# A change to a kernel

A Trainium2 kernel in raw Bass. Each change is traced through the code before it is run; then its result is given, and at the end why.

## The inputs

From the reference program:

~~~python
kernel_name = 'mk_xattn_seq_d1_seqx_r2_d3dc25'
_drawn_inputs = setup_inputs
def setup_inputs(seed: int=0):
    np.random.seed(seed)
    _w = jnp.asarray
    def _rec_inputs():
        import jax
        import jax.numpy as jnp
        _rk = jax.random.key(seed)
        x = -0.0003929 + 0.9999 * jax.random.normal(jax.random.fold_in(_rk, 1), (8, 512, 1024), jnp.float32)
        _lenS = 512 - jax.random.randint(jax.random.fold_in(_rk, 7), (8,), 0, max(1, 512 // 4) + 1, jnp.int32)
        _lenS2 = 512 - jax.random.randint(jax.random.fold_in(_rk, 8), (8,), 0, max(1, 512 // 4) + 1, jnp.int32)
        _ctx_2048P = jax.random.normal(jax.random.fold_in(_rk, 11), (8, 16, 1024), jnp.float32)
        _ctx_2048c = jax.random.dirichlet(jax.random.fold_in(_rk, 511), 0.3 * jnp.ones((16,), jnp.float32), (8, 512))
        _ctx_2048t = jnp.einsum('bsk,bkd->bsd', _ctx_2048c, _ctx_2048P)
        _ctx_2048t = _ctx_2048t * jax.lax.rsqrt(jnp.mean(jnp.square(_ctx_2048t)) + 1e-12) * 0.953939
        ctx_2048 = 2.81802e-05 + 1.00001 * (_ctx_2048t + 0.3 * jax.random.normal(jax.random.fold_in(_rk, 611), (8, 512, 1024), jnp.float32))
        return (x, ctx_2048)
    x, ctx_2048 = _rec_inputs()
    def _L0_xattn_setup():
        import jax, jax.numpy as jnp
        import numpy as np
        B, C1, C2, N = (8, 512, 512, 1024)
        D = C2 // 8
        key = jax.random.key(seed)
        ks = jax.random.split(key, 8)
        s1 = 1.0 / np.sqrt(C1)
        s2 = 1.0 / np.sqrt(C2)
        return {'x1': jax.random.normal(ks[0], (B, C1, N), jnp.float32), 'x2': jax.random.normal(ks[1], (B, C2, N), jnp.float32), 'Wq': jax.random.uniform(ks[2], (D, C1), jnp.float32, -s1, s1), 'bq': jax.random.uniform(ks[3], (D,), jnp.float32, -s1, s1), 'Wk': jax.random.uniform(ks[4], (D, C2), jnp.float32, -s2, s2), 'bk': jax.random.uniform(ks[5], (D,), jnp.float32, -s2, s2), 'Wv': jax.random.uniform(ks[6], (C1, C2), jnp.float32, -s2, s2), 'bv': jax.random.uniform(ks[7], (C1,), jnp.float32, -s2, s2)}
    _L0_xattn_all = _L0_xattn_setup()
    _L0_xattn_in = {k: v for k, v in _L0_xattn_all.items() if k in ('Wq', 'bq', 'Wk', 'bk', 'Wv', 'bv')}
    del _L0_xattn_all
    return {'x': x, 'ctx_2048': ctx_2048, 'L0_xattn_Wq': _L0_xattn_in['Wq'], 'L0_xattn_bq': _L0_xattn_in['bq'], 'L0_xattn_Wk': _L0_xattn_in['Wk'], 'L0_xattn_bk': _L0_xattn_in['bk'], 'L0_xattn_Wv': _L0_xattn_in['Wv'], 'L0_xattn_bv': _L0_xattn_in['bv']}
def setup_inputs(seed=0):
    import zlib
    import numpy as np
    out = dict(_drawn_inputs(seed))
    spreads = {}
    factors = {'L0_xattn_bq': 2.746, 'L0_xattn_bk': 8.0}
    for name, (base, spread) in spreads.items():
        noise = np.random.default_rng([zlib.crc32(name.encode()), seed]).standard_normal(out[name].shape)
        drawn = base * np.exp(spread * noise) if base else spread * noise
        out[name] = jnp.asarray(drawn.astype(out[name].dtype))
    for name, factor in factors.items():
        out[name] = (out[name] * factor).astype(out[name].dtype)
    return out
~~~

## The kernel

This version passes the check below. Lines that stand in the diff are not repeated here, as marked.

~~~python
from contextlib import ExitStack
import concourse.bass as bass
from concourse import mybir
F32 = mybir.dt.float32
F32R = mybir.dt.float32r
ACT = mybir.ActivationFunctionType
ALU = mybir.AluOpType
AX_X = mybir.AxisListType.X
B, C, N, D = 8, 512, 1024, 64
P = 128
KT = C // P
CT = C // P
MT = N // P
HALVES = 2
NH = N // HALVES
NT = NH // P
ST = HALVES * NT
OG = HALVES * CT
ACC = MT + OG
OUTS = 4
FREE = 2
def build(nc, x1_d, x2_d, wq_d, bq_d, wk_d, bk_d, wv_d, bv_d, out_d):
    with ExitStack() as ctx:
        def sb(name, shape, dt):
            return ctx.enter_context(nc.sbuf_tensor(name, shape, dt))
        def psum(name, shape):
            return ctx.enter_context(nc.psum_tensor(name, shape, F32))
        def sem(name):
            return ctx.enter_context(nc.semaphore(name))
        x1 = sb("x1", [P, 2 * KT * N], F32)
        x2 = sb("x2", [P, 2, N], F32)
        xs_hi = sb("xs_hi", [P, KT, N], F32R)
        xs_lo = sb("xs_lo", [P, KT, N], F32R)
        vt_hi = sb("vt_hi", [P, MT, C], F32R)
        vt_lo = sb("vt_lo", [P, MT, C], F32R)
        probs = sb("probs", [P, NT, N], F32)
        pt_hi = sb("pt_hi", [P, MT, NH], F32R)
        pt_lo = sb("pt_lo", [P, MT, NH], F32R)
        q_st = sb("q_st", [P, N], F32R)
        k_hh = sb("k_hh", [P, N], F32R)
        k_ll = sb("k_ll", [P, N], F32R)
        cross = sb("cross", [D, N], F32)
        full = sb("full", [D, N], F32)
        o_sb = sb("o_sb", [P, OUTS, NH], F32)
        wv_hi = sb("wv_hi", [P, KT, C], F32R)
        wv_lo = sb("wv_lo", [P, KT, C], F32R)
        wq_s = sb("wq_s", [P, KT, P], F32R)
        wk_s = sb("wk_s", [P, KT, P], F32R)
        ident = sb("ident", [P, P], F32)
        bias_q = sb("bias_q", [D, 1], F32)
        bias_k = sb("bias_k", [D, 1], F32)
        bias_v = sb("bias_v", [P, CT], F32)
        negmax = sb("negmax", [P, ST], F32)
        rowsum = sb("rowsum", [P, ST], F32)
        inv = sb("inv", [P, ST], F32)
# ... lines 56 to 82 stand in the diff
        s_qlo = sem("s_qlo")
        s_khi = sem("s_khi")
        s_klo = sem("s_klo")
        s_s = sem("s_s")
        s_max = sem("s_max")
        s_exp = sem("s_exp")
        s_inv = sem("s_inv")
        s_norm = sem("s_norm")
        s_t = sem("s_t")
        s_thi = sem("s_thi")
        s_tlo = sem("s_tlo")
        s_v = sem("s_v")
        s_vhi = sem("s_vhi")
        s_o = sem("s_o")
        s_acc = sem("s_acc")
        block = ctx.enter_context(nc.Block())
# ... lines 99 to 104 stand in the diff
                sp.dma_start(x2[:, k % 2, :], x2_d[b, k * P:(k + 1) * P, :]).then_inc(s_x2[k % 2], 16)
            def store(b, h, c):
                g = h * CT + c
                sp.wait_ge(s_acc, b * ACC + FREE + MT + g + 1)
                sp.dma_start(out_d[b, c * P:(c + 1) * P, h * NH:(h + 1) * NH],
                             o_sb[:, g % OUTS, :]).then_inc(s_out[g % OUTS], 16)
            def batch(b, last):
# ... lines 112 to 144 stand in the diff
            for i in range(OUTS):
# ... lines 146 to 193 stand in the diff
                act.wait_ge(s_v, b * MT + m + 1)
                copy(vt_hi[:, m, :], acc_ps[:, m % 2, :]).then_inc(s_vhi, 1)
            def t_hi(b, h, m):
                act.wait_ge(s_t, b * 2 * MT + h * MT + m + 1)
# ... lines 198 to 242 stand in the diff
        @block.vector
# ... lines 244 to 267 stand in the diff
                nc.vector.reciprocal(inv[:, t:t + 1], rowsum[:, t:t + 1]).then_inc(s_inv, 1)
                dve.wait_ge(s_inv, b * ST + t + 1)
                nc.vector.tensor_scalar(probs[:, t % NT, :], probs[:, t % NT, :], inv[:, t:t + 1], None,
                                        ALU.mult).then_inc(s_norm, 1)
            def v_lo(b, m):
                dve.wait_ge(s_vhi, b * MT + m + 1)
                sub(vt_lo[:, m, :], acc_ps[:, m % 2, :], vt_hi[:, m, :]).then_inc(s_acc, 1)
            def t_lo(b, h, m):
                dve.wait_ge(s_thi, b * 2 * MT + h * MT + m + 1)
                sub(pt_lo[:, m, :], t_ps[:, m % 2, :], pt_hi[:, m, :]).then_inc(s_tlo, 1)
            def out(b, h, c):
                g = h * CT + c
                dve.wait_ge(s_o, b * OG + g + 1)
                dve.wait_ge(s_out[g % OUTS], (b * HALVES + h + 1) * 16)
                nc.vector.scalar_tensor_tensor(
                    out=o_sb[:, g % OUTS, :], in0=acc_ps[:, g % 2, :], scalar=bias_v[:, c:c + 1],
# ... lines 284 to 307 stand in the diff
                out(b, 0, 3)
# ... lines 309 to 373 stand in the diff
                if t == 0:
                    pe.wait_ge(s_qsum, b + 1)
                    pe.wait_ge(s_qlo, b + 1)
                    pe.wait_ge(s_klo, b * 2 + 2)
                elif t == 1:
# ... lines 379 to 388 stand in the diff
                pe.wait_ge(s_tlo, b * 2 * MT + h * MT + m + 1)
                for i in range(NT):
# ... lines 391 to 404 stand in the diff
                if m == 0:
                    pe.wait_ge(s_acc, b * ACC + MT + g + 1)
                if c == 0:
                    if h == 0 and m == MT - 1:
                        pe.wait_ge(s_acc, b * ACC + FREE + MT)
                    pe.wait_ge(s_tlo, b * 2 * MT + FREE + h * MT + m + 1)
                cols = slice(c * P, (c + 1) * P)
                for v, p in ((vt_hi, pt_hi), (vt_hi, pt_lo), (vt_lo, pt_hi)):
                    mm = nc.tensor.matmul(acc_ps[:, g % 2, :], v[:, m, cols], p[:, m, :],
                                          start=(m == 0 and v is vt_hi and p is pt_hi),
                                          stop=(m == MT - 1 and v is vt_lo))
                if m == MT - 1:
# ... lines 417 to 436 stand in the diff
                            scores_here(b, NT + 2 * c + m // 4)
# ... lines 438 to 443 stand in the diff
                    for m in range(MT):
                        if not last:
                            if c == 1 and m == 0:
                                k_next(nb)
# ... lines 448 to 463 stand in the diff
_INS = ["x", "ctx_2048", "L0_xattn_Wq", "L0_xattn_bq", "L0_xattn_Wk", "L0_xattn_bk", "L0_xattn_Wv", "L0_xattn_bv"]
def kernel(**inputs):
    import numpy as _np
    import concourse.bacc as _bacc
    from concourse import mybir as _mybir
    from concourse.bass_utils import run_bass_kernel_spmd as _run
    nc = _bacc.Bacc("TRN2", target_bir_lowering=False, num_devices=1)
    arrays, args = {}, []
    for name in _INS:
        a = _np.asarray(inputs[name])
        if a.ndim == 2:
            a = a.T
        if name == "L0_xattn_bv":
            a = a.reshape(CT, P).T.reshape(C)
        a = _np.ascontiguousarray(a)
        arrays[f"in_{name}_dram"] = a
        args.append(nc.dram_tensor(f"in_{name}_dram", a.shape, _mybir.dt.from_np(a.dtype), kind="ExternalInput").ap())
    out = nc.dram_tensor("out_dram", (B, C, N), F32, kind="ExternalOutput").ap()
    build(nc, *args, out)
    r = _run(nc, [arrays], core_ids=[0])
    return r.results[0]["out_dram"]
~~~

## The check

Each version is built for the chip and then run in the instruction-level simulator with its race detector on. The run must end, and the outputs must be finite and agree with the reference within bounds. A version can fail by a data race, a semaphore race, a deadlock, NaN or inf, wrong values, a read of memory that it has not written, or a refusal by the build. The simulator fills memory that was never written with NaN and refuses most reads of bytes that still belong to an earlier tile.

## Change 1, to the kernel above

~~~diff
--- before.py
+++ after.py
@@ -56,27 +56,35 @@
         wv_raw = probs[:, 0:2, :].rearrange("p a (k c) -> p (a k) c", c=C)
         wq_raw = probs[:, 2, 0:KT * D].rearrange("p (k d) -> p k d", d=D)
         wk_raw = probs[:, 2, KT * D:2 * KT * D].rearrange("p (k d) -> p k d", d=D)
-        x0_hi = vt_hi[:].rearrange("p (k a) c -> p k (a c)", k=KT)
-        x0_lo = vt_lo[:].rearrange("p (k a) c -> p k (a c)", k=KT)
+        x0_hi = pt_hi[:].rearrange("p (k a) n -> p k (a n)", k=KT)
+        x0_lo = pt_lo[:].rearrange("p (k a) n -> p k (a n)", k=KT)
         acc_ps = psum("acc_ps", [P, 2, NH])
         s_ps = psum("s_ps", [P, 2, 2, NH])
         t_ps = psum("t_ps", [P, 2, NH])
-        s_w = sem("s_w")
-        s_wv = sem("s_wv")
+        s_wk = sem("s_wk")
+        s_wq = sem("s_wq")
+        s_wv = [sem(f"s_wv_{k}") for k in range(KT)]
+        s_x20 = [sem(f"s_x20_{k}") for k in range(KT)]
         s_x1 = [sem(f"s_x1_{k}") for k in range(KT)]
         s_x2 = [sem(f"s_x2_{i}") for i in range(2)]
         s_out = [sem(f"s_out_{i}") for i in range(OUTS)]
         s_id0 = sem("s_id0")
         s_id = sem("s_id")
-        s_whi = sem("s_whi")
-        s_wlo = sem("s_wlo")
-        s_x0hi = sem("s_x0hi")
-        s_x0lo = sem("s_x0lo")
-        s_xhi = sem("s_xhi")
-        s_xlo = sem("s_xlo")
+        s_wkhi = sem("s_wkhi")
+        s_wklo = sem("s_wklo")
+        s_wqhi = sem("s_wqhi")
+        s_wqlo = sem("s_wqlo")
+        s_wvhi = sem("s_wvhi")
+        s_wvlo = sem("s_wvlo")
+        s_x1hi = sem("s_x1hi")
+        s_x1lo_e = sem("s_x1lo_e")
+        s_x1lo_o = sem("s_x1lo_o")
+        s_x2hi = sem("s_x2hi")
+        s_x2lo = sem("s_x2lo")
         s_q = sem("s_q")
         s_k = sem("s_k")
-        s_cross = sem("s_cross")
+        s_qcross = sem("s_qcross")
+        s_kcross = sem("s_kcross")
         s_qsum = sem("s_qsum")
         s_ksum = sem("s_ksum")
         s_qhi = sem("s_qhi")
@@ -99,6 +107,8 @@
         def x1_tile(b, k, lo=0, n=N):
             at = (b % 2) * (KT * N) + (k * N + lo)
             return x1[:, bass.ds(at, n)]
+        def x2_raw0(k):
+            return x1_tile(1, k)
         @block.sync
         def _(sp):
             def load_x2(b, k):
@@ -112,33 +122,31 @@
                 if not last:
                     nb = b + 1
                     sp.wait_ge(s_acc, b * ACC + FREE)
+                    sp.wait_ge(s_x2lo, b * KT + KT)
                     for k in range(KT):
                         sp.dma_start(x1_tile(nb, k),
                                      x1_d[nb, k * P:(k + 1) * P, :]).then_inc(s_x1[k], 16)
                     for k in range(2):
-                        sp.wait_ge(s_xlo, b * 2 * KT + 3 + k)
                         load_x2(nb, k)
                 for h in range(HALVES):
                     for c in range(CT):
                         store(b, h, c)
                         if not last and h == 0 and c in (1, 2):
-                            sp.wait_ge(s_xlo, b * 2 * KT + 2 * KT + c)
+                            sp.wait_ge(s_x2lo, b * KT + KT + c)
                             load_x2(nb, 1 + c)
-            for k in range(2):
+            sp.dma_start(wk_raw, wk_d.rearrange("(k p) d -> p k d", p=P)).then_inc(s_wk, 16)
+            for k in range(KT):
+                rows = slice(k * P, (k + 1) * P)
+                sp.dma_start(x2_raw0(k), x2_d[0, rows, :]).then_inc(s_x20[k], 16)
+                sp.dma_start(wv_raw[:, k, :], wv_d[rows, :]).then_inc(s_wv[k], 16)
+                if k == 0:
+                    sp.dma_start(bias_k[:], bk_d.rearrange("(d a) -> d a", a=1)).then_inc(s_wk, 16)
+            for k in range(KT):
                 sp.dma_start(x1_tile(0, k), x1_d[0, k * P:(k + 1) * P, :]).then_inc(s_x1[k], 16)
-            sp.dma_start(wq_raw, wq_d.rearrange("(k p) d -> p k d", p=P)).then_inc(s_w, 16)
-            sp.dma_start(wk_raw, wk_d.rearrange("(k p) d -> p k d", p=P)).then_inc(s_w, 16)
-            sp.dma_start(bias_q[:], bq_d.rearrange("(d a) -> d a", a=1)).then_inc(s_w, 16)
-            sp.dma_start(bias_k[:], bk_d.rearrange("(d a) -> d a", a=1)).then_inc(s_w, 16)
-            sp.dma_start(bias_v[:], bv_d.rearrange("(p c) -> p c", p=P)).then_inc(s_w, 16)
-            for k in range(2, KT):
-                sp.dma_start(x1_tile(0, k), x1_d[0, k * P:(k + 1) * P, :]).then_inc(s_x1[k], 16)
-            load_x2(0, 0)
-            load_x2(0, 1)
-            sp.dma_start(wv_raw, wv_d.rearrange("(k p) c -> p k c", p=P)).then_inc(s_wv, 16)
-            for k in range(2, KT):
-                sp.wait_ge(s_xlo, k - 1)
-                load_x2(0, k)
+                if k == 0:
+                    sp.dma_start(wq_raw, wq_d.rearrange("(k p) d -> p k d", p=P)).then_inc(s_wq, 16)
+                    sp.dma_start(bias_q[:], bq_d.rearrange("(d a) -> d a", a=1)).then_inc(s_wq, 16)
+                    sp.dma_start(bias_v[:], bv_d.rearrange("(p c) -> p c", p=P)).then_inc(s_wq, 16)
             with sp.Fori(0, B - 1) as b:
                 batch(b, False)
             batch(B - 1, True)
@@ -146,48 +154,49 @@
                 sp.wait_ge(s_out[i], 16 * (B * OG // OUTS + 1))
         @block.gpsimd
         def _(pool):
+            def low(out, src, hi):
+                return nc.gpsimd.tensor_tensor(out, src, hi.bitcast(F32), ALU.subtract)
             nc.gpsimd.memset(ident[:], 0.0).then_inc(s_id0, 1)
             pool.wait_ge(s_id0, 1)
             nc.gpsimd.affine_select(out=ident[:], in_=ident[:], compare_op=ALU.not_equal, fill=1.0, base=0,
                                     pattern=[[-1, P]], channel_multiplier=1).then_inc(s_id, 1)
-            def low(k, src):
-                nc.gpsimd.tensor_tensor(xs_lo[:, k, :], src, xs_hi[:, k, :].bitcast(F32),
-                                        ALU.subtract).then_inc(s_xlo, 1)
-            for k in range(KT):
-                pool.wait_ge(s_xhi, k + 1)
-                low(k, x2[:, k % 2, :])
+            for k in (0, 2):
+                pool.wait_ge(s_x1hi, k + 1)
+                low(x0_lo[:, k, :], x1_tile(0, k), x0_hi[:, k, :]).then_inc(s_x1lo_e, 1)
             with pool.Fori(0, B - 1) as b:
-                done = b * 2 * KT + KT
+                for k in (0, 2):
+                    pool.wait_ge(s_x1hi, b * KT + KT + k + 1)
+                    low(xs_lo[:, k, :], x1_tile(b + 1, k), xs_hi[:, k, :]).then_inc(s_x1lo_e, 1)
                 for k in range(KT):
-                    pool.wait_ge(s_xhi, done + k + 1)
-                    low(k, x1_tile(b + 1, k))
-                for k in range(KT):
-                    pool.wait_ge(s_xhi, done + KT + k + 1)
-                    low(k, x2[:, k % 2, :])
+                    pool.wait_ge(s_x2hi, b * KT + KT + k + 1)
+                    low(xs_lo[:, k, :], x2[:, k % 2, :], xs_hi[:, k, :]).then_inc(s_x2lo, 1)
         @block.scalar
         def _(act):
             def copy(out, in_):
                 return nc.scalar.activation(out, in_, ACT.Copy)
+            def round_x1(b, k):
+                act.wait_ge(s_x1[k], (b + 1) * 16)
+                copy(xs_hi[:, k, :], x1_tile(b, k)).then_inc(s_x1hi, 1)
             def round_x2(b, k):
-                act.wait_ge(s_x2[k % 2], (b * 2 + k // 2 + 1) * 16)
-                copy(xs_hi[:, k, :], x2[:, k % 2, :]).then_inc(s_xhi, 1)
+                act.wait_ge(s_x2[k % 2], (b * 2 + k // 2 - 1) * 16)
+                copy(xs_hi[:, k, :], x2[:, k % 2, :]).then_inc(s_x2hi, 1)
             def cross_rows(slot):
-                copy(cross[:], s_ps[D:2 * D, slot, :, :].rearrange("p a n -> p (a n)")).then_inc(s_cross, 1)
-            def q_post(b, slot):
+                return copy(cross[:], s_ps[D:2 * D, slot, :, :].rearrange("p a n -> p (a n)"))
+            def q_post(b):
                 act.wait_ge(s_q, b + 1)
-                cross_rows(slot)
+                cross_rows(0).then_inc(s_qcross, 1)
                 act.wait_ge(s_qsum, b + 1)
                 copy(q_st[0:D, :], full[:]).then_inc(s_qhi, 1)
-            def k_post(b, slot):
+            def k_cross(b):
                 act.wait_ge(s_k, b + 1)
-                act.wait_ge(s_qsum, b + 1)
-                cross_rows(slot)
+                cross_rows(1).then_inc(s_kcross, 1)
+            def k_high(b):
                 act.wait_ge(s_ksum, b + 1)
                 for half in range(2):
                     copy(k_hh[half * D:(half + 1) * D, :], full[:]).then_inc(s_khi, 1)
-            def exp(b, t, slot):
+            def exp(b, t):
                 act.wait_ge(s_max, b * ST + t + 1)
-                nc.scalar.activation(probs[:, t % NT, :], s_ps[:, slot, :, :].rearrange("p a n -> p (a n)"),
+                nc.scalar.activation(probs[:, t % NT, :], s_ps[:, t % 2, :, :].rearrange("p a n -> p (a n)"),
                                      ACT.Exp, bias=negmax[:, t:t + 1],
                                      accum_out=rowsum[:, t:t + 1]).then_inc(s_exp, 1)
             def v_hi(b, m):
@@ -198,45 +207,75 @@
                 copy(pt_hi[:, m, :], t_ps[:, m % 2, :]).then_inc(s_thi, 1)
             def batch(b, last):
                 nb = b + 1
-                for m in range(MT):
-                    v_hi(b, m)
-                    if m >= 2:
-                        t_hi(b, 0, m - 2)
+                if not last:
+                    round_x1(nb, 0)
+                    round_x1(nb, 1)
                 t_hi(b, 0, MT - 2)
                 t_hi(b, 0, MT - 1)
-                for i in range(NT):
-                    exp(b, NT + i, i % 2)
-                    if not last:
-                        act.wait_ge(s_x1[i], (b + 2) * 16)
-                        copy(xs_hi[:, i, :], x1_tile(nb, i)).then_inc(s_xhi, 1)
-                if not last:
-                    q_post(nb, 0)
+                exp(b, 4)
+                if not last:
+                    round_x1(nb, 2)
+                exp(b, 5)
+                if not last:
+                    round_x1(nb, 3)
+                exp(b, 6)
+                exp(b, 7)
+                if not last:
+                    q_post(nb)
                     round_x2(nb, 0)
                     round_x2(nb, 1)
                 for m in range(MT):
                     t_hi(b, 1, m)
-                    if not last and m in (3, 6):
-                        round_x2(nb, 2 + (m == 6))
-                if not last:
-                    k_post(nb, 1)
-                    for i in range(NT):
-                        exp(nb, i, i % 2)
-            act.wait_ge(s_w, 5 * 16)
-            copy(wq_s[:, :, 0:D], wq_raw).then_inc(s_whi, 1)
-            copy(wk_s[:, :, 0:D], wk_raw).then_inc(s_whi, 1)
+                    if not last and m == 3:
+                        round_x2(nb, 2)
+                    if not last and m == 6:
+                        round_x2(nb, 3)
+                if last:
+                    return
+                k_cross(nb)
+                k_high(nb)
+                for t in range(NT):
+                    exp(nb, t)
+                for m in range(MT):
+                    v_hi(nb, m)
+                    if m >= 2:
+                        t_hi(nb, 0, m - 2)
+            act.wait_ge(s_wk, 2 * 16)
+            copy(wk_s[:, :, 0:D], wk_raw).then_inc(s_wkhi, 1)
             for k in range(KT):
+                act.wait_ge(s_x20[k], 16)
+                copy(xs_hi[:, k, :], x2_raw0(k)).then_inc(s_x2hi, 1)
+                act.wait_ge(s_wv[k], 16)
+                copy(wv_hi[:, k, :], wv_raw[:, k, :]).then_inc(s_wvhi, 1)
+            def round_x0(k):
                 act.wait_ge(s_x1[k], 16)
-                copy(x0_hi[:, k, :], x1_tile(0, k)).then_inc(s_x0hi, 1)
-            for k in range(KT):
-                round_x2(0, k)
-                if k == 1:
-                    act.wait_ge(s_wv, 16)
-                    copy(wv_hi[:], wv_raw).then_inc(s_whi, 1)
-            q_post(0, 0)
-            k_post(0, 1)
-            act.wait_ge(s_wlo, 3)
-            for i in range(NT):
-                exp(0, i, i % 2)
+                copy(x0_hi[:, k, :], x1_tile(0, k)).then_inc(s_x1hi, 1)
+            act.wait_ge(s_wq, 3 * 16)
+            copy(wq_s[:, :, 0:D], wq_raw).then_inc(s_wqhi, 1)
+            round_x0(0)
+            k_cross(0)
+            v_hi(0, 0)
+            round_x0(1)
+            v_hi(0, 1)
+            k_high(0)
+            round_x0(2)
+            v_hi(0, 2)
+            round_x0(3)
+            v_hi(0, 3)
+            q_post(0)
+            v_hi(0, 4)
+            v_hi(0, 5)
+            act.wait_ge(s_wqlo, 1)
+            act.wait_ge(s_wklo, 1)
+            act.wait_ge(s_wvlo, KT)
+            exp(0, 0)
+            exp(0, 1)
+            v_hi(0, 6)
+            exp(0, 2)
+            v_hi(0, 7)
+            exp(0, 3)
+            for m in range(MT - 2):
+                t_hi(0, 0, m)
             with act.Fori(0, B - 1) as b:
                 batch(b, False)
             batch(B - 1, True)
@@ -244,24 +283,29 @@
         def _(dve):
             def sub(out, a, hi):
                 return nc.vector.tensor_tensor(out, a, hi.bitcast(F32), ALU.subtract)
-            def join(b, nth, bias, slot, done):
-                dve.wait_ge(s_cross, b * 2 + nth + 1)
-                nc.vector.scalar_tensor_tensor(
+            def join(bias, slot):
+                return nc.vector.scalar_tensor_tensor(
                     out=full[:], in0=s_ps[0:D, slot, :, :].rearrange("p a n -> p (a n)"), scalar=bias[:, 0:1],
-                    in1=cross[:], op0=ALU.add, op1=ALU.add).then_inc(done, 1)
-            def q_post(b, slot):
-                join(b, 0, bias_q, slot, s_qsum)
+                    in1=cross[:], op0=ALU.add, op1=ALU.add)
+            def q_sum(b):
+                dve.wait_ge(s_qcross, b + 1)
+                join(bias_q, 0).then_inc(s_qsum, 1)
+            def q_low(b):
                 dve.wait_ge(s_qhi, b + 1)
                 sub(q_st[D:2 * D, :], full[:], q_st[0:D, :]).then_inc(s_qlo, 1)
-            def k_post(b, slot):
-                dve.wait_ge(s_qlo, b + 1)
-                join(b, 1, bias_k, slot, s_ksum)
+            def k_sum(b):
+                dve.wait_ge(s_kcross, b + 1)
+                join(bias_k, 1).then_inc(s_ksum, 1)
+            def k_low(b):
                 for half in range(2):
                     dve.wait_ge(s_khi, b * 2 + half + 1)
                     sub(k_ll[half * D:(half + 1) * D, :], full[:], k_hh[0:D, :]).then_inc(s_klo, 1)
-            def neg_max(b, t, slot):
+            def low_x1(b, k):
+                dve.wait_ge(s_x1hi, b * KT + k + 1)
+                sub(xs_lo[:, k, :], x1_tile(b, k), xs_hi[:, k, :]).then_inc(s_x1lo_o, 1)
+            def neg_max(b, t):
                 dve.wait_ge(s_s, b * ST + t + 1)
-                nc.vector.tensor_reduce(negmax[:, t:t + 1], s_ps[:, slot, :, :].rearrange("p a n -> p (a n)"),
+                nc.vector.tensor_reduce(negmax[:, t:t + 1], s_ps[:, t % 2, :, :].rearrange("p a n -> p (a n)"),
                                         AX_X, ALU.max, negate=True).then_inc(s_max, 1)
             def normalise(b, t):
                 dve.wait_ge(s_exp, b * ST + t + 1)
@@ -284,24 +328,25 @@
                     in1=x1_tile(b, c, h * NH, NH), op0=ALU.add, op1=ALU.add).then_inc(s_acc, 1)
             def batch(b, last):
                 nb = b + 1
-                for m in range(MT):
-                    v_lo(b, m)
-                    if m >= 2:
-                        t_lo(b, 0, m - 2)
+                neg_max(b, 4)
                 t_lo(b, 0, MT - 2)
                 t_lo(b, 0, MT - 1)
-                neg_max(b, 4, 0)
-                neg_max(b, 5, 1)
+                if not last:
+                    low_x1(nb, 1)
+                neg_max(b, 5)
                 normalise(b, 4)
                 out(b, 0, 0)
-                neg_max(b, 6, 0)
+                neg_max(b, 6)
                 normalise(b, 5)
-                neg_max(b, 7, 1)
+                if not last:
+                    low_x1(nb, 3)
+                neg_max(b, 7)
                 normalise(b, 6)
                 out(b, 0, 1)
                 normalise(b, 7)
                 if not last:
-                    q_post(nb, 0)
+                    q_sum(nb)
+                    q_low(nb)
                 out(b, 0, 2)
                 for m in range(MT - 1):
                     t_lo(b, 1, m)
@@ -309,65 +354,85 @@
                 t_lo(b, 1, MT - 1)
                 out(b, 1, 0)
                 if not last:
-                    k_post(nb, 1)
+                    k_sum(nb)
+                    k_low(nb)
                 out(b, 1, 1)
-                if not last:
-                    neg_max(nb, 0, 0)
+                if last:
+                    out(b, 1, 2)
+                    out(b, 1, 3)
+                    return
+                neg_max(nb, 0)
                 out(b, 1, 2)
-                if not last:
-                    neg_max(nb, 1, 1)
-                    normalise(nb, 0)
-                    neg_max(nb, 2, 0)
-                    normalise(nb, 1)
+                neg_max(nb, 1)
+                normalise(nb, 0)
+                neg_max(nb, 2)
+                normalise(nb, 1)
                 out(b, 1, 3)
-                if not last:
-                    neg_max(nb, 3, 1)
-                    normalise(nb, 2)
-                    normalise(nb, 3)
+                neg_max(nb, 3)
+                normalise(nb, 2)
+                normalise(nb, 3)
+                for m in range(MT):
+                    v_lo(nb, m)
+                    if m >= 2:
+                        t_lo(nb, 0, m - 2)
             for i in range(OUTS):
                 nc.vector.memset(o_sb[:, i, 0:1], 0.0).then_inc(s_out[i], 16)
             nc.vector.memset(negmax[:], 0.0).then_inc(s_acc, FREE)
             nc.vector.memset(rowsum[:], 0.0).then_inc(s_tlo, FREE)
-            dve.wait_ge(s_whi, 1)
-            sub(wq_s[:, :, D:2 * D], wq_raw, wq_s[:, :, 0:D]).then_inc(s_wlo, 1)
-            dve.wait_ge(s_whi, 2)
-            sub(wk_s[:, :, D:2 * D], wk_raw, wk_s[:, :, 0:D]).then_inc(s_wlo, 1)
+            dve.wait_ge(s_wkhi, 1)
+            sub(wk_s[:, :, D:2 * D], wk_raw, wk_s[:, :, 0:D]).then_inc(s_wklo, 1)
             for k in range(KT):
-                dve.wait_ge(s_x0hi, k + 1)
-                sub(x0_lo[:, k, :], x1_tile(0, k), x0_hi[:, k, :]).then_inc(s_x0lo, 1)
-            dve.wait_ge(s_whi, 3)
-            sub(wv_lo[:], wv_raw, wv_hi[:]).then_inc(s_wlo, 1)
-            q_post(0, 0)
-            k_post(0, 1)
-            neg_max(0, 0, 0)
-            neg_max(0, 1, 1)
+                dve.wait_ge(s_x2hi, k + 1)
+                sub(xs_lo[:, k, :], x2_raw0(k), xs_hi[:, k, :]).then_inc(s_x2lo, 1)
+                dve.wait_ge(s_wvhi, k + 1)
+                sub(wv_lo[:, k, :], wv_raw[:, k, :], wv_hi[:, k, :]).then_inc(s_wvlo, 1)
+            def low_x0(k):
+                dve.wait_ge(s_x1hi, k + 1)
+                sub(x0_lo[:, k, :], x1_tile(0, k), x0_hi[:, k, :]).then_inc(s_x1lo_o, 1)
+            dve.wait_ge(s_wqhi, 1)
+            sub(wq_s[:, :, D:2 * D], wq_raw, wq_s[:, :, 0:D]).then_inc(s_wqlo, 1)
+            k_sum(0)
+            v_lo(0, 0)
+            low_x0(1)
+            v_lo(0, 1)
+            k_low(0)
+            v_lo(0, 2)
+            low_x0(3)
+            v_lo(0, 3)
+            q_sum(0)
+            q_low(0)
+            v_lo(0, 4)
+            v_lo(0, 5)
+            neg_max(0, 0)
+            neg_max(0, 1)
             normalise(0, 0)
-            neg_max(0, 2, 0)
+            v_lo(0, 6)
+            neg_max(0, 2)
             normalise(0, 1)
-            neg_max(0, 3, 1)
+            v_lo(0, 7)
+            neg_max(0, 3)
             normalise(0, 2)
             normalise(0, 3)
+            for m in range(MT - 2):
+                t_lo(0, 0, m)
             with dve.Fori(0, B - 1) as b:
                 batch(b, False)
             batch(B - 1, True)
         @block.tensor
         def _(pe):
-            def project(weights, hi, lo, slot, tiles=None):
-                for k in range(KT):
-                    if tiles is not None:
-                        pe.wait_ge(tiles[0], tiles[1] + k)
-                    for part, x in enumerate((hi, lo)):
-                        for h in range(HALVES):
-                            mm = nc.tensor.matmul(s_ps[:, slot, h, :], weights[:, k, :],
-                                                  x[:, k, h * NH:(h + 1) * NH],
-                                                  start=(k == 0 and part == 0), stop=(k == KT - 1 and part == 1))
+            def project_tile(weights, hi, lo, slot, k):
+                for part, x in enumerate((hi, lo)):
+                    for h in range(HALVES):
+                        mm = nc.tensor.matmul(s_ps[:, slot, h, :], weights[:, k, :],
+                                              x[:, k, h * NH:(h + 1) * NH],
+                                              start=(k == 0 and part == 0), stop=(k == KT - 1 and part == 1))
                 return mm
-            def scores(b, t, slot):
+            def scores(t):
                 for h in range(HALVES):
                     cols = slice(h * NH, (h + 1) * NH)
-                    nc.tensor.matmul(s_ps[:, slot, h, :], q_st[:, t * P:(t + 1) * P], k_hh[:, cols],
+                    nc.tensor.matmul(s_ps[:, t % 2, h, :], q_st[:, t * P:(t + 1) * P], k_hh[:, cols],
                                      start=True, stop=False)
-                    mm = nc.tensor.matmul(s_ps[:, slot, h, :], q_st[:, t * P:(t + 1) * P], k_ll[:, cols],
+                    mm = nc.tensor.matmul(s_ps[:, t % 2, h, :], q_st[:, t * P:(t + 1) * P], k_ll[:, cols],
                                           start=False, stop=True)
                 mm.then_inc(s_s, 1)
             def scores_next(b, t):
@@ -379,10 +444,10 @@
                     pe.wait_ge(s_ksum, b + 1)
                 else:
                     pe.wait_ge(s_exp, b * ST + t - 1)
-                scores(b, t, t % 2)
+                scores(t)
             def scores_here(b, t):
                 pe.wait_ge(s_exp, b * ST + t - 1)
-                scores(b, t, t % 2)
+                scores(t)
             def turn(b, h, m):
                 if m == 0:
                     pe.wait_ge(s_norm, b * ST + (h + 1) * NT)
@@ -391,14 +456,17 @@
                     mm = nc.tensor.transpose(t_ps[:, m % 2, i * P:(i + 1) * P],
                                              probs[:, i, m * P:(m + 1) * P], ident[:])
                 mm.then_inc(s_t, 1)
+            def v_tile(m, k):
+                cols = slice(m * P, (m + 1) * P)
+                for x, w in ((xs_hi, wv_hi), (xs_hi, wv_lo), (xs_lo, wv_hi)):
+                    mm = nc.tensor.matmul(acc_ps[:, m % 2, :], x[:, k, cols], w[:, k, :],
+                                          start=(k == 0 and w is wv_hi and x is xs_hi),
+                                          stop=(k == KT - 1 and x is xs_lo))
+                return mm
             def v_group(b, m):
                 pe.wait_ge(s_acc, b * ACC + m + 1)
-                cols = slice(m * P, (m + 1) * P)
                 for k in range(KT):
-                    for x, w in ((xs_hi, wv_hi), (xs_hi, wv_lo), (xs_lo, wv_hi)):
-                        mm = nc.tensor.matmul(acc_ps[:, m % 2, :], x[:, k, cols], w[:, k, :],
-                                              start=(k == 0 and w is wv_hi and x is xs_hi),
-                                              stop=(k == KT - 1 and x is xs_lo))
+                    mm = v_tile(m, k)
                 mm.then_inc(s_v, 1)
             def out_part(b, h, c, m):
                 g = h * CT + c
@@ -417,20 +485,19 @@
                     mm.then_inc(s_o, 1)
             def q_next(b):
                 pe.wait_ge(s_exp, b * ST - 1)
-                pe.wait_ge(s_xlo, b * 2 * KT)
-                project(wq_s, xs_hi, xs_lo, 0).then_inc(s_q, 1)
+                pe.wait_ge(s_x1lo_e, b * 2 + 2)
+                pe.wait_ge(s_x1lo_o, b * 2 + 2)
+                for k in range(KT):
+                    mm = project_tile(wq_s, xs_hi, xs_lo, 0, k)
+                mm.then_inc(s_q, 1)
             def k_next(b):
                 pe.wait_ge(s_exp, b * ST)
-                pe.wait_ge(s_xlo, b * 2 * KT + KT)
-                project(wk_s, xs_hi, xs_lo, 1).then_inc(s_k, 1)
+                pe.wait_ge(s_x2lo, b * KT + KT)
+                for k in range(KT):
+                    mm = project_tile(wk_s, xs_hi, xs_lo, 1, k)
+                mm.then_inc(s_k, 1)
             def batch(b, last):
                 nb = b + 1
-                for m in range(MT):
-                    v_group(b, m)
-                    if m >= 2:
-                        turn(b, 0, m - 2)
-                turn(b, 0, MT - 2)
-                turn(b, 0, MT - 1)
                 for c in range(CT):
                     for m in range(MT):
                         if c < 2 and m % 4 == 0:
@@ -438,6 +505,8 @@
                         if c == 2 and m == 0 and not last:
                             q_next(nb)
                         out_part(b, 0, c, m)
+                        if c == 0 and m in (1, 3):
+                            turn(b, 0, MT - 2 + m // 2)
                         if c == CT - 1:
                             turn(b, 1, m)
                 for c in range(CT):
@@ -448,16 +517,43 @@
                             if (c, m) in ((2, 4), (3, 0), (3, 4)):
                                 scores_next(nb, 2 * c + m // 4 - 5)
                         out_part(b, 1, c, m)
-                if not last:
-                    scores_next(nb, 3)
+                if last:
+                    return
+                scores_next(nb, 3)
+                for m in range(MT):
+                    v_group(nb, m)
+                    if m >= 2:
+                        turn(nb, 0, m - 2)
             pe.wait_ge(s_id, 1)
-            pe.wait_ge(s_wlo, 1)
-            project(wq_s, x0_hi, x0_lo, 0, (s_x0lo, 1)).then_inc(s_q, 1)
-            pe.wait_ge(s_wlo, 2)
-            project(wk_s, xs_hi, xs_lo, 1, (s_xlo, 1)).then_inc(s_k, 1)
-            for t in range(NT):
-                scores_next(0, t)
-            pe.wait_ge(s_wlo, 3)
+            pe.wait_ge(s_wklo, 1)
+            pe.wait_ge(s_acc, FREE)
+            for k in range(KT):
+                pe.wait_ge(s_x2lo, k + 1)
+                mk = project_tile(wk_s, xs_hi, xs_lo, 1, k)
+                if k == KT - 1:
+                    mk.then_inc(s_k, 1)
+                pe.wait_ge(s_wvlo, k + 1)
+                for m in range(2):
+                    mv = v_tile(m, k)
+                    if k == KT - 1:
+                        mv.then_inc(s_v, 1)
+            v_group(0, 2)
+            v_group(0, 3)
+            pe.wait_ge(s_wqlo, 1)
+            for k in range(KT):
+                pe.wait_ge((s_x1lo_e, s_x1lo_o)[k % 2], k // 2 + 1)
+                mq = project_tile(wq_s, x0_hi, x0_lo, 0, k)
+            mq.then_inc(s_q, 1)
+            v_group(0, 4)
+            v_group(0, 5)
+            scores_next(0, 0)
+            scores_next(0, 1)
+            v_group(0, 6)
+            scores_next(0, 2)
+            v_group(0, 7)
+            scores_next(0, 3)
+            for m in range(MT - 2):
+                turn(0, 0, m)
             with pe.Fori(0, B - 1) as b:
                 batch(b, False)
             batch(B - 1, True)
~~~

### Trace

1. The hunks in order.
- Allocation: `x0_hi`/`x0_lo` move from `vt_*` to `pt_*`. The semaphores split into `s_wk`, `s_wq`, `s_wv[k]`, `s_x20[k]`, `s_x1hi`, `s_x1lo_e/_o`, `s_x2hi`, `s_x2lo`, `s_qcross`, `s_kcross` and others.
- `x2_raw0(k)` is `x1_tile(1, k)`: batch 0's x2 is staged in the odd half of `x1`.
- SP: new prologue order without waits. `batch` waits on `s_x2lo` before the next x1 loads.
- Pool: x1 tiles 0 and 2, then all x2 tiles. DVE takes x1 tiles 1 and 3.
- ACT/DVE: V work moves from the head of a batch to the tail of the previous one. The prologue projects K first, interleaved with V.
- PE: the same move. `v_tile` and `project_tile` are split out, and turns 6 and 7 fall inside `out_part`.

2. Views. `pt_hi` is [128, 8, 512], so `(k a) n` gives [128, 4, 1024], the shape `project_tile` needs. The first write over it is ACT `t_hi(0,0,0)`, after `q_post(0)` waited for `s_q` 1, when the Q projection is done. Pool and DVE reads of `x0_hi` precede it through `s_x1lo_e` and `s_x1lo_o`. `pt_lo` is overwritten by DVE after `q_sum(0)`. The alias closes.

3. Staged x2. DMA writes the odd half of `x1`; ACT reads it into `xs_hi`, and DVE reads it in `sub(xs_lo[:, k, :], x2_raw0(k), ...)`, incrementing `s_x2lo`. The batch 1 x1 load overwrites it. `sp.wait_ge(s_x2lo, b * KT + KT)` is 4 at b=0, which needs all four subtractions, each behind its `s_x2hi`. The bytes are safe.

4. Weights. `s_wk` 32 covers wk and bias_k; `s_wq` 48 covers wq, bias_q and bias_v. `exp(0,0)` overwrites `probs` only after `s_wqlo` 1, `s_wklo` 1 and `s_wvlo` 4. PE reads a wv tile after `s_wvlo` k+1. Each of these waits is for a full total.

5. Prologue PSUM. The K projection writes `s_ps` slot 1 (two banks), and V tiles 0 and 1 write `acc_ps` banks 0 and 1. Interleaved groups are in different banks, so one start flag does not clear another's bits (the Trainium skill, PSUM page: `first_mm` clears only its own bank). `v_group(0,2)` waits for `s_acc` 3 = FREE 2 + `v_lo(0,0)`. Q goes to slot 0, unused so far. `scores_next(0,0)` waits for `s_qsum` 1, so both readers of slot 0 are done; t=1 waits for `s_ksum`.

6. Can the prologue block? PE's V2 needs `v_lo(0,0)`; DVE's `k_sum(0)` before it needs `k_cross(0)`, which needs only K and `round_x0(0)`. Q needs `low_x0(3)`, which follows `k_low(0)`, fed by `k_high(0)`. V4 needs `v_lo(0,2)`, V6 needs `v_lo(0,4)`, and scores 2 needs `exp(0,0)`. Each item lies earlier on its queue, so no cycle.

7. `full` and `cross`. The old `dve.wait_ge(s_qlo, b + 1)` before the K join is gone. Can `q_sum(0)` overwrite `full` while `k_low(0)` reads it? ACT's reads are behind `s_khi`. DVE's own reads precede `low_x0(3)`, whose `s_x1lo_o` 2 leads through PE `s_q` and ACT `s_qcross` back to `q_sum`; VectorE is strict FIFO. In a batch, `q_low(nb)` precedes `out(b,0,2)`, whose `s_acc` gates a PE group that DVE waits for through `s_o` before `k_sum`. `cross` is rewritten only after ACT waited for `s_qsum` or `s_ksum`. Closed.

8. Counts in the loop. `q_next(1)` wants `s_x1lo_e` 4 and `s_x1lo_o` 4: 2 from the prologue and 2 from batch 0. Pool at b=0 waits for `s_x1hi` 5 and 7, and DVE for 6 and 8. `k_next(1)` wants `s_x2lo` 8. `round_x2(1,0)` wants `s_x2[0]` 16 and `round_x2(1,2)` 32; load (1,2) waits for `s_x2lo` 5. At nb=7 the x1lo waits are 16, matching 2 + 7*2.

9. `xs_hi` reuse. `round_x1(nb,0)` opens a batch after `v_hi(b,7)` waited for `s_v` b*8+8, so PE has finished with the old x2. `round_x2(nb,0)` follows `s_q`. `xs_lo` writes follow the high parts. Closed.

10. V at the tail. `v_group(1,0)` wants `s_acc` 17, with 18 reached after all outputs: at 17 only g=7 is outstanding, in bank 1, and bank 0 is free. m=1 wants 18. `vt_*` is overwritten after `s_v`, behind the older output matmuls. Turns 6 and 7 come at m=1 and m=3, before `out_part` m=6. The waits in `turn` beyond `s_norm` are left out.

11. Can SP block? `store(0,0,1)`, then `s_x2lo` 5, needs `round_x2(1,0)` after `q_post(1)`; `q_sum(1)` comes before `out(b,0,2)`, so it needs no later store. No cycle.

12. `s_x1[k]` remains. The prologue issues `x1_tile(0, k)` with `.then_inc(s_x1[k], 16)` and nothing makes SP wait for it. At b=0, SP waits for `s_acc` 2, which is only the `negmax` memset, and `s_x2lo` 4. It then issues `x1_tile(1, k)` with 16 more on the same `s_x1[k]`. Does `s_x2lo` 4 imply that the first load was consumed? DVE's four subtractions follow ACT's four x2 copies, which waited only for `s_wk`, `s_x20` and `s_wv`. ACT's `act.wait_ge(s_x1[k], 16)` in `round_x0` comes after those copies. No path leads from it to SP's second issue.

13. Before the change the path existed: ACT waited for every `s_x1[k]` in its x0 loop before `round_x2(0, ...)`, and SP waited for `s_xlo` 2 before reaching the batch. Reversing to x2 first removes it. Now both DMAs may be in flight, and the wait for 16 can be met by increments of either. The Trainium skill, DMA page, says that completion is not FIFO per issuing engine and that two in-flight DMAs sharing one semaphore can pass a wait early. Being issued first on SP does not help.

14. Later batches: loads for batch 2 wait for `s_acc` 18, after `out(0,1,3)`, itself after `q_sum(1)`, which needs `round_x1(1,k)` and its wait for 32. Only the first pair is unordered.

15. Weighing. Buffers, banks and counts close, and no cycle appears. The one fault is the pair of unordered increments on `s_x1[k]` around ACT's wait for 16 (steps 12 and 13). It holds in the order structure, though real timing would usually finish the first load early. The forecast is a semaphore race; the doubt is whether the detector treats loads of one queue as ordered.

Verdict before the run: it fails with a semaphore race (chance of passing: 35 in 100).

### Result

The version failed with a semaphore race.

~~~text
SemaphoreRace: Activation (I-313) waits for semaphore $111 s_x1_1 >= 16, which can be met by SP (I-66) (incremented it to 16) and also by SP (I-109) (incremented it to 32): on hardware the wait may pass after either.
~~~

## Trying a fix

Steps 12 and 13 found it. Activation I-313 is `round_x0(1)` waiting for `s_x1_1` >= 16; SP I-66 loads `x1_tile(0, 1)` and I-109 likely `x1_tile(1, 1)`. SP needs proof of all four such waits: `s_x1hi` 4, counted by the copies behind them.

~~~diff
--- before.py
+++ after.py
@@ -124,4 +124,5 @@
                     sp.wait_ge(s_acc, b * ACC + FREE)
                     sp.wait_ge(s_x2lo, b * KT + KT)
+                    sp.wait_ge(s_x1hi, b * KT + KT)
                     for k in range(KT):
                         sp.dma_start(x1_tile(nb, k),
~~~

At b=0 the new wait needs 4, reached only after every `round_x0` has passed its wait for 16, so all four second loads follow. ACT alone counts `s_x1hi`, four per batch, and at later b the older waits already imply the count. The four copies need only loads issued in the prologue, so SP should not block. The remaining risk is a second fault that this race hid, in the reordered prologue or the moved V work. Chance of passing: 86 in 100.

The patched version passed the check.

The run confirms that the added wait cures the fault; the patched version was not run on a chip. `b * KT + KT` holds back all four second loads until `round_x0(3)` is complete, so it gives up their overlap with ACT's copies up to there. A wait for `b * KT + k + 1` before each load would order each tile by its own copy; no run tested that. The message bears out "I-109 likely": it has I-109 raise `s_x1_1` from 16 to 32, and the second 16 on that semaphore comes from the load of `x1_tile(1, 1)` at b=0.

## Why change 1 failed

ACT's wait for 16 counts the first load's increments and not the second's. An increment that a wait did not count is safe when it is ordered after the wait, or after the increments that the wait counted. In change 1 the second load was ordered after neither: nothing on SP waited for the first load or for ACT's wait, and completion is not FIFO per issuing engine (the Trainium skill, DMA page). The patch supplies the first kind of order.

On a chip `round_x0(1)` could read a tile that has not fully landed; not run.

The trace in hindsight. The forecast was right, by the real cause. Step 12 decided it, and step 13 correctly named the lost protection. The result settles the doubt in step 15 whether the detector treats loads of one queue as ordered: for the increments of these two loads on `s_x1_1` it does not.

Step 4 is false in "Each of these waits is for a full total": PE's `s_wvlo` k+1 is a partial count before k=3, which is sound because DVE alone increments it, in tile order.

Step 6 is false in "`k_cross(0)`, which needs only K and `round_x0(0)`": ACT also passes `act.wait_ge(s_wq, 3 * 16)` before it. Those loads wait for nothing in the prologue, so the absence of a cycle stands, and the patched version ran to the end.

Step 10 is false in "The waits in `turn` beyond `s_norm` are left out": the kernel prints the only other one, `pe.wait_ge(s_tlo, b * 2 * MT + h * MT + m + 1)`, directly before `for i in range(NT):`, and no hunk changes it. With FREE 2 already on `s_tlo`, it holds turn m until the `t_lo` two turns earlier, so the `t_ps` bank is free.

To carry over. When a prologue is reordered so that another tensor is consumed first, check each semaphore that a later DMA reuses: the reuse is safe when the DMA's issue is ordered after the consumer's wait on the earlier value, or after the increments which that wait counted. Another tensor's progress is enough if it implies one of the two.
